# A change to a kernel

A Trainium2 kernel in raw Bass. Each change is traced through the code before it is run; then its result is given, and at the end why.

## The inputs

The reference program's inputs, by name, type and shape:

~~~text
x: float32 [2, 512, 512]
ctx_512: float32 [2, 1024, 128]
g_xattn: float32 [1]
g_ffn: float32 [1]
L0_xattn_Wq: float32 [2048, 512]
L0_xattn_w_kc_q: float32 [16, 128, 384]
L0_xattn_w_kc_kv: float32 [16, 128, 128]
L0_xattn_W_qr: float32 [16, 384, 64]
L0_xattn_W_kr: float32 [16, 128, 64]
L0_xattn_Wo: float32 [512, 2048]
L0_ffn_w1: float32 [2048, 512]
L0_ffn_g1: float32 [512]
L0_ffn_w2: float32 [2048, 512]
L0_ffn_g2: float32 [512]
L0_ffn_w3: float32 [512, 2048]
L0_ffn_g3: float32 [2048]
~~~

## The kernel

This version passes the check below. Parts that the changes do not touch are left out, as marked.

~~~python
from contextlib import ExitStack
import numpy as np
import concourse.bass as bass
from concourse import mybir
ALU = mybir.AluOpType
ACT = mybir.ActivationFunctionType
F32 = mybir.dt.float32
F32R = mybir.dt.float32r
BF16 = mybir.dt.bfloat16
FP8 = mybir.dt.float8e4
I32 = mybir.dt.int32
I16 = mybir.dt.int16
AX_X = mybir.AxisListType.X
P = 128
BATCH, SEQ, DIM = 2, 512, 512
LCTX, DC = 1024, 128
HEADS, HK, DCQ, R = 16, 128, 384, 64
FF = 2048
TOK = BATCH * SEQ
TT = TOK // P
ST = SEQ // P
LT = LCTX // P
DT = DIM // P
# ... lines 24 to 26 left out
NF = 512
WPARTS = 4
WHALF = FF // 2
# ... lines 30 to 38 left out
INV_STEP = {1: 0, 2: 1, 5: 2, 6: 3}
# ... lines 40 to 44 left out
ROUND_STEPS = {w: (5, 7) for w in range(4)}
SUM_HALVES, QUANT_HALVES, SUM_PAIRS = 6, 8, 4
SIDE = [
    {0: ("m",), 2: ("a",), 4: ("out", 3, 0), 5: ("out", 3, 1), 6: ("b", 0)},
    {0: ("b", 1), 2: ("q", 0), 4: ("out", 0, 0), 5: ("out", 0, 1)},
    {0: ("k", 0, 0), 1: ("k", 0, 1), 4: ("out", 1, 0), 5: ("out", 1, 1)},
    {0: ("k", 1, 0), 1: ("q", 1), 2: ("k", 1, 1), 4: ("out", 2, 0), 5: ("out", 2, 1)},
]
WK_AT = (1, 1)
KV1_AT = (1, 6)
def side_tasks(w, first, last):
    def wanted(task):
# ... lines 57 to 63 stand in the diff
PRO_INDEX = {t: i for i, t in enumerate(PROLOGUE_TASKS)}
LN1_GROUPS = (slice(0, 2), slice(2, 4), slice(4, 8))
def orders(first, last):
    seq = [t for w in range(4) for _, t in sorted(side_tasks(w, first, last).items())]
    skip = 2 if first else 0
    return {t: i + skip for i, t in enumerate(seq)}
def task_before(variant, w, c):
# ... lines 71 to 78 left out
HI_ORDER = {v: {t: i for i, t in enumerate([t for t in o if t[0] in HI_KINDS])} for v, o in ORDER.items()}
# ... lines 80 to 87 left out
def bank_users(first, last):
    users = []
    for w in range(4):
        side = side_tasks(w, first, last)
        for c in range(LT):
            users.append(("turn", w, c))
# ... lines 94 to 98 left out
PLACE = {v: {u: PLACE0[v] + i for i, u in enumerate(us)} for v, us in USERS.items()}
# ... lines 100 to 111 left out
def build(nc, A):
    with ExitStack() as ctx:
# ... lines 114 to 117 left out
        def sem(name):
            return ctx.enter_context(nc.semaphore(name))
        ident = sb("ident", [P, P])
        x_sb = sb("x_sb", [P, TT, DIM])
        small = sb("small", [P, 256])
        wq8 = sb("wq8", [P, 3 * WPARTS, FF], FP8)
# ... lines 124 to 140 left out
        f_w127 = small[:, 187:190]
# ... lines 142 to 150 left out
        xnT = sa("xnT", [P, DT, TOK])
# ... lines 152 to 163 left out
        a_sb = sa("a_sb", [P, DT, P])
# ... lines 165 to 170 left out
        et_hi = sa("et_hi", [P, ET_RING, NF], F32R)
        et_lo = sa("et_lo", [P, ET_RING, NF], F32R)
# ... lines 173 to 179 left out
        fs = sb("fs", [P, 64])
        identb = sb("identb", [P, P], BF16)
        qn12 = sb("qn12", [P, 2, 2, DIM], I16)
        q12T = sb("q12T", [P, 2, 2, DT, P], BF16)
# ... lines 184 to 186 left out
        sil = sb("sil", [P, 2, NF])
        h_f = sb("h_f", [P, 2, FF])
        hg = sb("hg", [P, 2, FF])
        junk_h = sb("junk_h", [P, FF])
        qn3 = sb("qn3", [P, 2, FF], I16)
        q3T = sb("q3T", [P, 2, FF // P, P], BF16)
        y_ms = fs[:, 0:8]
        y_rms = fs[:, 8:16]
        y_am = fs[:, 28:32]
        y_fac = fs[:, 32:36]
        y_deq = fs[:, 36:40]
        h_ms = fs[:, 40:42]
        h_rms = fs[:, 42:44]
        h_am4 = fs[:, 44:52]
# ... lines 201 to 206 stand in the diff
        ps_b = pst("ps_b", [P, 3, NF])
        ps_et, ps_side = ps_b[:, 0:2, :], ps_b[:, 2, :]
        ps_s4 = ps_s[:, :, :].rearrange("p a (b c) -> p (a b) c", c=NF)
        XT_BANK = (ps_s4[:, 0, :], ps_s4[:, 1, :], ps_b[:, 1, :], ps_b[:, 2, :], ps_ctx[:, :], ps_b[:, 1, :], ps_b[:, 2, :], ps_b[:, 0, :])
        KVT_BANK = (ps_s4[:, 2, :], ps_s4[:, 3, :], ps_b[:, 1, :], ps_b[:, 2, :])
        xn = E[:, 1, :, :].rearrange("p a b -> p (a b)").rearrange("p (t d) -> p t d", d=DIM)
        early = wq8[:, :, :].rearrange("p a b -> p (a b)").bitcast(F32)
        kv_raw = early[:, 0:BATCH * LCTX].rearrange("p (b l d) -> p b l d", b=BATCH, d=DC)
        rot = early[:, BATCH * LCTX:2 * BATCH * LCTX].rearrange("p (b l d) -> p b l d", b=BATCH, d=DC)
        trig = w_stage[:, 0, 0:LT * DC].rearrange("p (c l d) -> p c l d", c=2, d=DC // 2)
        ld_x = [sem("ld_x" + str(i)) for i in range(TT // 2)]
        ld_ctx, ld_trig, ld_wq = [sem("ld_ctx0"), sem("ld_ctx1")], sem("ld_trig"), sem("ld_wq")
        ld_const, ld_gate = sem("ld_const"), sem("ld_gate")
        ld_qw, ld_kr, ld_bw, ld_g, ld_g3 = (sem(n) for n in ("ld_qw", "ld_kr", "ld_bw", "ld_g", "ld_g3"))
        ld_w = [sem("ld_w0"), sem("ld_w1")]
        dve_pro, pow_done, xnt_psum, xnt_copied = (sem(n) for n in ("dve_pro", "pow_done", "xnt_psum", "xnt_copied"))
        xn_dve, xn_pool = sem("xn_dve"), sem("xn_pool")
        kv0_front, kv0_back, kv1_ready = (sem(n) for n in ("kv0_front", "kv0_back", "kv1_ready"))
        ln_var, ln_bias, rope_pool, kvlo_ready = (sem(n) for n in ("ln_var", "ln_bias", "rope_pool", "kvlo_ready"))
        kvhi_ready, kvt_psum, kvthi_ready, kvt_ready = (
            sem(n) for n in ("kvhi_ready", "kvt_psum", "kvthi_ready", "kvt_ready"))
        gate_ready, mz_zeroed = sem("gate_ready"), sem("mz_zeroed")
        side_done, side_hi, side_freed = sem("side_done"), sem("side_hi"), sem("side_freed")
        wkhi_ready, wk_ready = sem("wkhi_ready"), sem("wk_ready")
        scores_done, max_done, exp_done, inv_done, scaled = (
            sem(n) for n in ("scores_done", "max_done", "exp_done", "inv_done", "scaled"))
        et_done, ethi_done, et_split, pv_done, ctxhi_done, ctx_done = (
            sem(n) for n in ("et_done", "ethi_done", "et_split", "pv_done", "ctxhi_done", "ctx_done"))
        pool_passed, pe_passed, dve_passed, act_passed = (sem(n) for n in ("pool_passed", "pe_passed", "dve_passed", "act_passed"))
        w_taken, w_total, mean_chain, w_tanh_ready, w_tern_ready = (
            sem(n) for n in ("w_taken", "w_total", "mean_chain", "w_tanh_ready", "w_tern_ready"))
# ... lines 238 to 243 left out
        def rope_parts(eng, b, ls):
# ... lines 245 to 251 left out
            return (lambda: eng.tensor_tensor(pairs(rot, 0, half), pairs(kv_raw, half, DC), table(1, 0, half), ALU.mult),
                    lambda: eng.tensor_tensor(pairs(rot, half, DC), pairs(kv_raw, 0, half), table(1, half, DC), ALU.mult),
                    lambda: eng.tensor_tensor(pairs(kv_raw, 0, DC), pairs(kv_raw, 0, DC), table(0, 0, DC), ALU.mult),
                    lambda: eng.tensor_tensor(kv_raw[:, b, ls, :], kv_raw[:, b, ls, :], rot[:, b, ls, :], ALU.add))
        FRONT, BACK, WHOLE = slice(0, LT // 2), slice(LT // 2, LT), slice(0, LT)
        def is0(p):
            return isinstance(p, int) and p == 0
        def unit_ahead(p, w, n):
            return (p, w + n) if w + n < 4 else (p + 1, w + n - 4)
        def next_unit(p, w):
            return unit_ahead(p, w, 1)
        y_ready, yg_ready, yam_ready, yms_ready, yrms_ready, yfac_chain, q12_ready, ydeq_ready = (
            sem(n) for n in ("y_ready", "yg_ready", "yam_ready", "yms_ready", "yrms_ready",
                             "yfac_chain", "q12_ready", "ydeq_ready"))
        t12_done, q12T_ready, gate_done, up_done, sil_done, h_done, hg_done, ham_ready = (
            sem(n) for n in ("t12_done", "q12T_ready", "gate_done", "up_done", "sil_done", "h_done", "hg_done",
                             "ham_ready"))
# ... lines 269 to 275 stand in the diff
        HC = FF // NF
# ... lines 277 to 296 stand in the diff
        TURN_AT = {(3, 0): (-1, 1), (3, 2): (0, 0)}
        TURNED_AT = {(3, 0): (-1, 1), (3, 2): (0, 0)}
        GATE_UP_AT = {(3, 1): 0, (3, 3): 1, (3, 5): 2, (3, 7): 3}
        SILU_AT = {(3, 2): 0, (3, 4): 1, (3, 6): 2}
        PRODUCT_AT = {(3, 2): 0, (3, 4): 1, (3, 6): 2}
        HMAX_AT = {(3, 4): 0, (3, 6): 1}
        LN2_GROUPS = (slice(0, 2), slice(2, ST), slice(ST, 6), slice(6, TT))
        def t12_bank(t):
            return (ps_s4[:, 3, :] if isinstance(t, int) and t < 1 else ps_ctx[:, :]).bitcast(BF16)
        def x_tile(t):
            return x_sb[:, bass.ds(t, 1), :].rearrange("p o d -> p (o d)")
        def ffn_sp(sp):
# ... lines 309 to 313 left out
            with sp.Fori(0, TT) as t:
                sp.wait_ge(side_read, t + (SIDE_READ0 + 1))
                sp.dma_start(out_dram[:, bass.ds(t, 1), :], x_sb[:, bass.ds(t, 1), :]).then_inc(stored, 16)
            sp.wait_ge(stored, 16 * TT)
        def ln2_root(pool, i):
            cols = LN2_GROUPS[i]
            pool.wait_ge(ln2_var, i + 1)
            nc.gpsimd.tensor_tensor(ln2_rstd[:, cols], ln2_eps[:, cols], minus_half[:, cols], ALU.pow).then_inc(ln2_done, 1)
# ... lines 322 to 325 left out
        def normed(pool, t, k):
            if not (isinstance(t, int) and t < 0):
                pool.wait_ge(q12_ready, t + 1)
            pool.wait_ge(y_ready, t + 3)
            for i in range(2):
                nc.gpsimd.tensor_tensor(yg[:, k, i, :], y_f[:, k, :], g12[:, i, :], ALU.mult).then_inc(yg_ready, 1)
        def gain(pool, t, k, c):
            cols = slice(c * NF, (c + 1) * NF)
            if c == 0 and not (isinstance(t, int) and t < 2):
                pool.wait_ge(q3_ready, t - 1)
            pool.wait_ge(h_done, 4 * t + (c + 1))
            nc.gpsimd.tensor_tensor(hg[:, k, cols], h_f[:, k, cols], g3[:, cols], ALU.mult).then_inc(hg_done, 1)
        def hidden_root(pool, t, k):
            ms = h_ms[:, k:k + 1]
            pool.wait_ge(hms_ready, t + 1)
            pool.sem_inc(pool_passed, 1)
            nc.gpsimd.tensor_scalar(ms, ms, 1.0 / FF, RMS_EPS, ALU.mult, ALU.add).then_inc(hms_scaled, 1)
            pool.wait_ge(hms_scaled, t + 1)
            nc.gpsimd.tensor_tensor(h_rms[:, k:k + 1], ms, minus_half[:, 0:1], ALU.pow).then_inc(hrms_ready, 1)
        def ffn_pool_early(pool, t):
            if t == 1:
# ... lines 347 to 379 stand in the diff
            pe.wait_ge(q12T_ready, 2 if early and c == 1 else t + 1)
            if not (early and c < 2):
                pe.wait_ge(h_done, 4 * t + (c - 1))
            pe.sem_inc(pe_passed, 1)
            for i, done in ((0, gate_done), (1, up_done)):
                for d in range(DT):
                    last = nc.tensor.matmul(ps_s4[:, 2 * i + c % 2, :], q12T[:, k, i, d, :],
                                            wq8[:, DT * i + d, cols], start=(d == 0), stop=(d == DT - 1))
                last.then_inc(done, 1)
        def turn_rows(pe, t, k):
            pe.wait_ge(q12_ready, t + 2)
            if not (isinstance(t, int) and t < 0):
                pe.wait_ge(q12T_ready, t + 1)
            t12 = t12_bank(t).rearrange("p (i c s) -> p i c s", i=2, c=DT)
            for i in range(2):
                for d in range(DT):
                    last = nc.tensor.transpose(t12[:, i, d, :], qn12[:, 1 - k, i, d * P:(d + 1) * P].bitcast(BF16), identb[:, :])
# ... lines 397 to 406 left out
        def ffn_pe(pe):
            t3 = ps_et.rearrange("p a b -> p (a b)").bitcast(BF16).rearrange("p (a c s) -> p a c s", a=2, c=8)
            def step(t, k, mm=False, norm=False, turn=False, quant=False, out=False):
                for c in range(HC):
                    if mm:
                        gate_up(pe, t, k, c)
                    if isinstance(t, int) and t == 1 and c == 0:
                        for s in range(2):
                            pe_last_out(pe, s)
                    if turn and c == 0:
                        turn_rows(pe, t, k)
                    if out and c in T3_AT:
                        a = T3_AT.index(c)
                        if a == 0:
                            pe.wait_ge(q3_ready, t - 1)
                        pe.wait_ge(et_free, 2 * t + (a - 5 + ET_FREE0))
# ... lines 423 to 429 stand in the diff
                    for f in range(FF // P):
# ... lines 431 to 437 stand in the diff
                nc.scalar.activation(f_scr[:, 3:6], f_scr[:, 0:3], ACT.Ln).then_inc(atanh_act, 1)
            else:
                act.wait_ge(atanh_dve, 5)
                nc.scalar.activation(f_scr[:, 6:9], f_atanh, ACT.Tanh).then_inc(atanh_act, 1)
        def norm_act(act, t, k):
            act.wait_ge(ln2_bias, t + 3)
            if not (isinstance(t, int) and t < 0):
                act.wait_ge(yg_ready, 2 * t + 2)
            nc.scalar.activation(y_f[:, k, :], x_tile(t + 2), ACT.Identity, bias=small[:, bass.ds(t + 218, 1)],
                                 scale=small[:, bass.ds(t + 210, 1)]).then_inc(y_ready, 1)
        def silu(act, t, k, c):
            if c == 0:
                act.wait_ge(ydeq_ready, t + 1)
            act.wait_ge(gate_done, 4 * t + (c + 1))
            nc.scalar.activation(sil[:, c % 2, :], ps_s4[:, c % 2, :], ACT.Silu,
                                 scale=y_deq[:, 2 * k:2 * k + 1]).then_inc(sil_done, 1)
        def turned_rows(act, t, k):
            act.wait_ge(t12_done, t + 2)
            copy_act(q12T[:, 1 - k, :, :, :].rearrange("p i c s -> p (i c s)"), t12_bank(t).bitcast(I16)).then_inc(q12T_ready, 1)
        def hidden_square(act, t, k):
            if not (isinstance(t, int) and t < 1):
                act.wait_ge(hms_ready, t)
            act.wait_ge(h_done, 4 * t + 4)
            nc.scalar.activation(junk_h[:, :], h_f[:, k, :], ACT.Square, accum_out=h_ms[:, k:k + 1]).then_inc(hms_ready, 1)
        def ffn_act_early(act, w, c):
            if (w, c) in TURNED_AT:
                turned_rows(act, *TURNED_AT[w, c])
            if (w, c) in NORM_AT:
                norm_act(act, *NORM_AT[w, c])
            if (w, c) in ATANH_ACT_AT:
                atanh_act_part(act, ATANH_ACT_AT[w, c])
            if (w, c) in SILU_AT:
                silu(act, 0, 0, SILU_AT[w, c])
# ... lines 471 to 480 stand in the diff
                    if out and c in T3_AT:
# ... lines 482 to 496 stand in the diff
            ins.then_inc(ffn_chain, 1)
            dve.wait_ge(ffn_chain, chain_count[0])
        def ln2_stats(dve, i):
            tiles = range(TT)[LN2_GROUPS[i]]
            if i < 3:
                dve.wait_ge(side_freed, side_index(7, "last", ("out", i, 1)) + 1)
            else:
                dve.wait_ge(side_read, SIDE_READ0)
            for t in tiles:
                last = nc.vector.bn_stats(ln_st[:, t, :], x_sb[:, t, :])
# ... lines 507 to 511 left out
            nc.vector.tensor_scalar(ln2_eps[:, cols], ln2_mv[:, cols, 1], LN_EPS, None, ALU.add).then_inc(ln2_var, 1)
        def ln2_negbias(dve, i):
            cols = LN2_GROUPS[i]
            dve.wait_ge(ln2_done, i + 1)
            nc.vector.scalar_tensor_tensor(ln2_nbias[:, cols], ln2_mv[:, cols, 0], -1.0, ln2_rstd[:, cols], ALU.mult, ALU.mult)\
                .then_inc(ln2_bias, cols.stop - cols.start)
            link(dve, nc.vector.tensor_tensor(y_ms[:, cols], ln2_rstd[:, cols], ln2_rstd[:, cols], ALU.mult))
            link(dve, nc.vector.tensor_tensor(y_ms[:, cols], y_ms[:, cols], ln2_mv[:, cols, 1], ALU.mult))
            nc.vector.tensor_scalar(y_ms[:, cols], y_ms[:, cols], RMS_EPS, None, ALU.add).then_inc(yms_ready, 1)
        def atanh_part(dve, i):
            one_m, arg = f_scr[:, 9:12], f_scr[:, 0:3]
            if i == 0:
                nc.vector.tensor_scalar(one_m, w_mean, -1.0, 1.0, ALU.mult, ALU.add).then_inc(atanh_dve, 1)
# ... lines 525 to 527 left out
                nc.vector.tensor_scalar(f_scr[:, 15:18], w_mean, 1.0, None, ALU.add).then_inc(atanh_dve, 1)
                dve.wait_ge(atanh_dve, 3)
                nc.vector.tensor_tensor(arg, f_scr[:, 15:18], f_scr[:, 12:15], ALU.mult).then_inc(atanh_dve, 1)
            elif i == 1:
                dve.wait_ge(atanh_act, 1)
                nc.vector.tensor_scalar(f_atanh, f_scr[:, 3:6], 0.5, None, ALU.mult).then_inc(atanh_dve, 1)
                link(dve, nc.vector.tensor_tensor(f_scr[:, 15:18], f_scr[:, 15:18], one_m, ALU.mult))
                link(dve, nc.vector.reciprocal(f_scr[:, 12:15], f_scr[:, 15:18]))
            else:
                dve.wait_ge(atanh_act, 2)
                link(dve, nc.vector.tensor_tensor(f_scr[:, 6:9], w_mean, f_scr[:, 6:9], ALU.subtract))
                link(dve, nc.vector.tensor_tensor(f_scr[:, 6:9], f_scr[:, 6:9], f_scr[:, 12:15], ALU.mult))
                link(dve, nc.vector.tensor_tensor(f_atanh, f_atanh, f_scr[:, 6:9], ALU.add))
                link(dve, nc.vector.tensor_scalar(f_atanh, f_atanh, 1.0 / QMAX, None, ALU.mult))
                link(dve, nc.vector.tensor_scalar(f_w127, f_atanh, g_tanh[:, 1:2], None, ALU.mult))
        def scales(dve, am, rms, fac, chain, at):
# ... lines 544 to 546 left out
            chained(0, nc.vector.tensor_scalar(am, am, rms, 1e-4, ALU.mult, ALU.max))
            chained(1, nc.vector.reciprocal(fac, am))
            ins = nc.vector.tensor_scalar(fac, fac, rms, QMAX, ALU.mult, ALU.mult)
            chained(2, ins)
        def norm_max(dve, t, k):
            dve.wait_ge(yg_ready, 2 * t + 6)
            nc.vector.tensor_reduce(y_am[:, 2 * k:2 * k + 2], yg[:, k, :, :], AX_X, ALU.max,
                                    apply_absolute_value=True).then_inc(yam_ready, 1)
        def norm_quant(dve, t, k):
            dve.wait_ge(yrms_ready, t + 3)
            dve.wait_ge(yam_ready, t + 3)
            scales(dve, y_am[:, 2 * k:2 * k + 2], fs[:, bass.ds(t + 10, 1)], y_fac[:, 2 * k:2 * k + 2], yfac_chain, 3 * t + 6)
            if not (isinstance(t, int) and t < 0):
                dve.wait_ge(t12_done, t + 1)
            for i in range(2):
                last = nc.vector.tensor_scalar(qn12[:, k, i, :], yg[:, k, i, :], y_fac[:, 2 * k + i:2 * k + i + 1], QMAX,
                                               ALU.mult, ALU.min)
            last.then_inc(q12_ready, 1)
        def norm_deq(dve, t, k):
            if not (isinstance(t, int) and t < 0):
                dve.wait_ge(h_done, 4 * t + 4)
            nc.vector.tensor_tensor(y_deq[:, 2 * k:2 * k + 2], y_am[:, 2 * k:2 * k + 2], f_atanh[:, 0:2], ALU.mult)\
                .then_inc(ydeq_ready, 1)
        def dve_last_outs(dve):
            for s in range(2):
                dve.wait_ge(side_done, LAST_SIDE + s + 1)
                x = x_sb[:, 6 + s, :]
                nc.vector.scalar_tensor_tensor(x, ps_b[:, s % 3, :], g_tanh[:, 0:1], x, ALU.mult, ALU.add)\
                    .then_inc(side_freed if s == 0 else side_read, 1)
            dve.sem_inc(et_free, ET_FREE0)
        def product(dve, t, k, c):
            cols = slice(c * NF, (c + 1) * NF)
            if c == 0 and not (isinstance(t, int) and t < 2):
                dve.wait_ge(hms_ready, t - 1)
                dve.wait_ge(hg_done, 4 * t - 4)
            dve.wait_ge(up_done, 4 * t + (c + 1))
            dve.wait_ge(sil_done, 4 * t + (c + 1))
            nc.vector.scalar_tensor_tensor(h_f[:, k, cols], ps_s4[:, 2 + c % 2, :], y_deq[:, 2 * k + 1:2 * k + 2],
                                           sil[:, c % 2, :], ALU.mult, ALU.mult).then_inc(h_done, 1)
        def chunk_max(dve, t, k, c):
            dve.wait_ge(hg_done, 4 * t + (c + 1))
            nc.vector.tensor_reduce(h_am4[:, 4 * k + c:4 * k + c + 1], hg[:, k, c * NF:(c + 1) * NF], AX_X,
                                    ALU.max, apply_absolute_value=True).then_inc(ham_ready, 1)
        def ffn_dve_early(dve, w, c):
            at = (w, c)
            if at in STATS_AT:
                ln2_stats(dve, STATS_AT[at])
            if at in NEGBIAS_AT:
                ln2_negbias(dve, NEGBIAS_AT[at])
                if NEGBIAS_AT[at] == 0:
                    nc.vector.tensor_copy(identb[:, :], ident[:, :])
            if at in ATANH_DVE_AT:
                atanh_part(dve, ATANH_DVE_AT[at])
            if at in ROWMAX_AT:
                norm_max(dve, *ROWMAX_AT[at])
            if at in ROWQUANT_AT:
                norm_quant(dve, *ROWQUANT_AT[at])
            if at in ROWDEQ_AT:
                norm_deq(dve, *ROWDEQ_AT[at])
            if at in PRODUCT_AT:
                product(dve, 0, 0, PRODUCT_AT[at])
# ... lines 608 to 645 stand in the diff
                if norm:
                    norm_max(dve, t, k)
                if mm:
                    product(dve, t, k, 2)
                    chunk_max(dve, t, k, 1)
                    product(dve, t, k, 3)
                if norm:
                    norm_quant(dve, t, k)
                if mm:
                    chunk_max(dve, t, k, 2)
                if norm:
# ... lines 657 to 675 stand in the diff
            sp.dma_start(wkcq_s[:, :, :, :], A["wkcqT"][bass.ds(p, 1)].rearrange("o q h t k -> q (o h) t k")).then_inc(ld_qw, 16)
            sp.dma_start(wqr_s[:, :, :, :], A["wqr"][bass.ds(p, 1)].rearrange("o q h t r -> q (o h) t r")).then_inc(ld_qw, 16)
        def load_wq(sp, p):
            sp.dma_start(wq_s[:, :, :], A["wq"][bass.ds(p, 1)].rearrange("o h k d -> k (o h) d")).then_inc(ld_wq, 16)
        def load_kr(sp, p):
            sp.dma_start(wkr_s[:, :, :], A["wkr"][bass.ds(p, 1)].rearrange("o h d r -> d (o h) r")).then_inc(ld_kr, 16)
        def load_bw(sp, p):
# ... lines 683 to 709 left out
        def _(sp):
            def load_x(i):
                sp.dma_start(x_sb[:, 2 * i:2 * i + 2, :], x_dram[:, 2 * i:2 * i + 2, :]).then_inc(ld_x[i], 16)
# ... lines 713 to 719 left out
            with sp.Fori(1, 4) as p:
                sp_pair(sp, p, "mid", "sum")
            with sp.Fori(4, 7) as p:
                sp_pair(sp, p, "mid", "quant")
            sp_pair(sp, 7, "last", None)
            ffn_sp(sp)
        def pool_scale(pool, p, w, t):
# ... lines 727 to 730 left out
            nc.gpsimd.tensor_scalar(e, e, rowinv[:, k:k + 1], 1.0, ALU.mult, ALU.mult).then_inc(scaled, 1)
        def pool_unit(pool, p, w, last=False):
# ... lines 733 to 736 left out
        def pool_pair(pool, p, last=False):
            for w in range(4 - last):
                if last and w == 2:
                    ln2_root(pool, 0)
                pool_unit(pool, *next_unit(p, w), last=last and w == 2)
        @block.gpsimd
        def _(pool):
# ... lines 744 to 749 left out
            def normed_row(t):
                pool.wait_ge(ln_bias, 1 if t < ST else 2)
                nc.gpsimd.tensor_scalar(xn[:, t, :], x_sb[:, t, :], ln_rstd[:, t:t + 1], ln_nbias[:, t:t + 1],
                                        ALU.mult, ALU.add).then_inc(xn_pool, 1)
# ... lines 754 to 756 left out
            turn_a, turn_b, scale, add = rope_parts(nc.gpsimd, 0, BACK)
# ... lines 758 to 760 left out
            scale().then_inc(rope_pool, 1)
            pool.wait_ge(rope_pool, 2)
            add().then_inc(kv0_back, 1)
# ... lines 764 to 767 left out
            turn_a, turn_b, scale, add = rope_parts(nc.gpsimd, 1, WHOLE)
# ... lines 769 to 771 left out
            scale().then_inc(rope_pool, 1)
# ... lines 773 to 776 left out
            add().then_inc(kv1_ready, 1)
# ... lines 778 to 795 left out
        def side_matmuls(pe, p, variant, task, into, at=None):
# ... lines 797 to 887 left out
        def pe_pair(pe, p, variant, mean=False):
            for w in range(4):
                tasks = side_tasks(w, variant == "first", variant == "last")
                for c in range(LT):
# ... lines 892 to 895 left out
                    wait_bank(pe, p, variant, ("turn", w, c))
# ... lines 897 to 982 left out
        def copy_act(out, in_):
            return nc.scalar.activation(out, in_, ACT.Copy)
        def side_high(act, p, variant, task, bank_in, at=None):
# ... lines 986 to 998 left out
        def kv_high(act, b):
# ... lines 1000 to 1004 left out
            copy_act(kv_hi[:, b, :, :], kv_raw[:, b, :, :]).then_inc(kvhi_ready, 1)
        def wk_high(act, ready):
            act.wait_ge(ld_kr, ready)
            copy_act(wk_hi[:, :, :], wkr_s[:, :, :]).then_inc(wkhi_ready, 1)
        def exp_tile(act, p, w, t):
            act.wait_ge(max_done, 16 * p + (4 * w + t + 1))
            k = (w % 2) * ST + t
            nc.scalar.activation(E[:, w % 2, t, :], ps_s[:, t % 2, :], ACT.Exp, bias=negmax[:, k:k + 1],
                                 accum_out=rowsum[:, k:k + 1]).then_inc(exp_done, 1)
        def ctx_high(act, p, w):
            act.wait_ge(pv_done, 32 * p + (8 * w + 8))
            copy_act(ctx_hi[:, w % 2, :], ps_ctx[:, :]).then_inc(ctxhi_done, 1)
# ... lines 1017 to 1024 left out
        def tanh_half(act, p, g):
# ... lines 1026 to 1028 left out
            act.wait_ge(ld_w[half], 8 * halves_before(p, "quant") + 16 * (j + 1))
# ... lines 1030 to 1032 left out
        def act_pair(act, p, variant, mode):
            g = 0
            for w in range(4):
                for c in range(LT):
# ... lines 1037 to 1044 left out
                    copy_act(et_hi[:, c % ET_RING, :], ps_b[:, bank_of(variant, ("turn", w, c)), :]).then_inc(ethi_done, 1)
# ... lines 1046 to 1060 left out
        def _(act):
# ... lines 1062 to 1068 left out
            def kvt_high(g):
                b, half = divmod(g, 2)
                act.wait_ge(kvt_psum, g + 1)
                copy_act(kvT_hi[:, b, half * NF:(half + 1) * NF], KVT_BANK[g]).then_inc(kvthi_ready, 1)
            def xnt_copy(t):
                act.wait_ge(xnt_psum, t + 1)
                copy_act(xnT[:, :, t * P:(t + 1) * P], XT_BANK[t].rearrange("p (c s) -> p c s", c=DT)).then_inc(xnt_copied, 1)
# ... lines 1076 to 1087 left out
            for t in range(4, TT):
# ... lines 1089 to 1100 left out
            with act.Fori(1, 4) as p:
                act_pair(act, p, "mid", "sum")
            with act.Fori(4, 7) as p:
                act_pair(act, p, "mid", "quant")
            act_pair(act, 7, "last", None)
            silu(act, 0, 0, 3)
# ... lines 1107 to 1110 left out
        def side_low(dve, p, variant, task, bank_in, at=None, hi_at=None):
# ... lines 1112 to 1119 left out
            elif kind == "a":
                last = nc.vector.tensor_copy(a_sb[:, :, :].rearrange("p c r -> p (c r)"), bank_in)
            elif kind == "k":
                _, b, j = task
                cols = slice(j * NF, (j + 1) * NF)
                last = lo_part(k_lo[:, b, cols], bank_in, k_hi[:, b, cols])
            elif kind == "q":
                rows = query_rows(task)
                last = lo_part(q_lo[:, task[1], rows], bank_in[:, 0:rows.stop - rows.start], q_hi[:, task[1], rows])
            elif kind == "b":
                last = lo_part(b_lo[:, task[1], :], bank_in, b_hi[:, task[1], :])
            else:
                x = x_sb[:, 2 * task[1] + task[2], :]
                last = nc.vector.scalar_tensor_tensor(x, bank_in, g_tanh[:, 0:1], x, ALU.mult, ALU.add)
# ... lines 1134 to 1140 left out
        def max_tile(dve, p, w, t):
            dve.wait_ge(scores_done, 16 * p + (4 * w + t + 1))
            k = (w % 2) * ST + t
            nc.vector.tensor_reduce(negmax[:, k:k + 1], ps_s[:, t % 2, :], AX_X, ALU.max, negate=True).then_inc(max_done, 1)
        def inv_tile(dve, p, w, t):
            dve.wait_ge(exp_done, 16 * p + (4 * w + t + 1))
            k = (w % 2) * ST + t
            nc.vector.reciprocal(rowinv[:, k:k + 1], rowsum[:, k:k + 1]).then_inc(inv_done, 1)
# ... lines 1149 to 1151 left out
        wq8_words = wq8[:, :, :].rearrange("p a b -> p (a b)").bitcast(I32)
        def round_half(dve, p, g):
            j, half = divmod(g, 2)
            rounded = halves_before(p, "quant") - SUM_HALVES * SUM_PAIRS
            dve.wait_ge(w_tanh_ready, rounded + (g + 1))
            dve.wait_ge(w_taken, halves_before(p, "quant") + g)
            dve.sem_inc(dve_passed, 1)
            nc.vector.tensor_scalar(w_tern[:, :], w_stage[:, half, :], MAGIC, MAGIC, ALU.add, ALU.subtract, saturate=False)\
                .then_inc(w_tern_ready, 1)
            dve.wait_ge(w_tern_ready, rounded + (g + 1))
            at = p * (WPARTS * FF // 4) + (j * FF // 4 + half * WHALF // 4 - SUM_PAIRS * WPARTS * FF // 4)
            nc.vector.tensor_copy(wq8_words[:, bass.ds(at, WHALF // 4)], w_tern[:, :].bitcast(I32)).then_inc(w_taken, 1)
        def dve_pair(dve, p, variant, mode):
            g = 0
            for w in range(4):
                scores = not (variant == "last" and w == 3)
                for c in range(LT):
                    quant = c in ROUND_STEPS[w] and mode == "quant"
                    if c == CTX_STEP and w:
                        ctx_low(dve, p, w - 1)
                    elif c == CTX_STEP and variant != "first":
                        ctx_low(dve, p - 1, 3)
                    task = task_before(variant, w, c)
                    if task:
                        side_low(dve, p, variant, task, ps_b[:, bank_of(variant, task), :])
                    if c in MAX_FIRST and scores:
                        max_tile(dve, *next_unit(p, w), MAX_FIRST[c])
# ... lines 1179 to 1186 stand in the diff
                        wk_low(dve, p + 2)
                    if (w, c) == KV1_AT and variant == "first":
                        kv_low(dve, 1)
                    if quant:
                        round_half(dve, p, g)
                        g += 1
                    if variant == "last":
                        ffn_dve_early(dve, w, c)
        @block.vector
        def _(dve):
# ... lines 1197 to 1203 left out
            def stats(i):
                cols = LN1_GROUPS[i]
                for t in range(TT)[cols]:
                    if t % 2 == 0:
                        dve.wait_ge(ld_x[t // 2], 16)
                    last = nc.vector.bn_stats(ln_st[:, t, :], x_sb[:, t, :])
                link(last)
                for t in range(TT)[cols]:
                    last = nc.vector.bn_aggr(ln_mv[:, t, :], ln_st[:, t, :])
                link(last)
                nc.vector.tensor_scalar(ln_eps[:, cols], ln_mv[:, cols, 1], LN_EPS, None, ALU.add).then_inc(ln_var, 1)
            def negbias(i):
                cols = LN1_GROUPS[i]
                dve.wait_ge(pow_done, i + 1)
                nc.vector.scalar_tensor_tensor(ln_nbias[:, cols], ln_mv[:, cols, 0], -1.0, ln_rstd[:, cols], ALU.mult, ALU.mult)\
                    .then_inc(ln_bias, 1)
            def normed_row(t):
                nc.vector.tensor_scalar(xn[:, t, :], x_sb[:, t, :], ln_mv[:, t, 0:1], ln_rstd[:, t:t + 1],
                                        ALU.subtract, ALU.mult).then_inc(xn_dve, 1)
            def task(i):
                side_low(dve, 0, "first", PROLOGUE_TASKS[i], prologue_bank(i), at=i, hi_at=i - 2)
            def kvt_low(g):
                b, hf = divmod(g, 2)
                cols = slice(hf * NF, (hf + 1) * NF)
# ... lines 1228 to 1235 left out
            turn_a, turn_b, scale, add = rope_parts(nc.vector, 0, FRONT)
            turn_a()
            link(turn_b())
            link(scale())
            add().then_inc(kv0_front, 1)
# ... lines 1241 to 1255 left out
            inv_tile(dve, 0, 0, 0)
            normed_row(5)
            inv_tile(dve, 0, 0, 1)
# ... lines 1259 to 1261 left out
            inv_tile(dve, 0, 0, 2)
            inv_tile(dve, 0, 0, 3)
# ... lines 1264 to 1271 left out
            with dve.Fori(1, 4) as p:
                dve_pair(dve, p, "mid", "sum")
            dve.wait_ge(w_total, 1)
            nc.vector.tensor_reduce(w_mean, mean_psum.rearrange("p (j c) -> p j c", j=3), AX_X, ALU.add).then_inc(mean_chain, 1)
            dve.wait_ge(mean_chain, 1)
            nc.vector.tensor_scalar(w_mean, w_mean, -2.0 / (DIM * FF), None, ALU.mult).then_inc(mean_chain, 1)
            dve.wait_ge(mean_chain, 2)
            nc.vector.tensor_scalar(w_eps, w_mean, RMS_EPS, None, ALU.add).then_inc(mean_chain, 1)
            dve.wait_ge(mean_chain, 3)
            nc.vector.reciprocal(w_inv, w_eps).then_inc(mean_chain, 1)
            with dve.Fori(4, 7) as p:
# ... lines 1283 to 1320 left out
~~~

## The check

Each version is built for the chip and then run in the instruction-level simulator with its race detector on. The run must end, and the outputs must be finite and agree with the reference within bounds. A version can fail by a data race, a semaphore race, a deadlock, NaN or inf, wrong values, a read of memory that it has not written, or a refusal by the build. The simulator fills memory that was never written with NaN and refuses most reads of bytes that still belong to an earlier tile.

## Change 1, to the kernel above

~~~diff
--- before.py
+++ after.py
@@ -57,7 +57,8 @@
         before = task[:2] == ("out", 3)
         behind = task[0] in ("m", "a", "k", "q")
         return not (first and before or last and behind)
-    return {c: task for c, task in SIDE[w].items() if wanted(task)}
+    early = last and w == 3
+    return {c - early: task for c, task in SIDE[w].items() if wanted(task)}
 PROLOGUE_TASKS = [("m",), ("a",), ("k", 0, 0), ("k", 0, 1), ("q", 0, 0), ("q", 0, 1), ("q", 1), ("k", 1, 0), ("k", 1, 1)]
 CTX_BANK = 3
 PRO_BANK = (0, 1, CTX_BANK, 0, 2, 0, CTX_BANK, 0, CTX_BANK)
@@ -201,6 +202,8 @@
         h_am = fs[:, 52:54]
         h_fac = fs[:, 54:56]
         h_deq = fs[:, 56:58]
+        h_sq4 = fs[:, 58:62]
+        h_deq_last = fs[:, 62:63]
         g3 = E[:, 0, 0:2, :].rearrange("p a b -> p (a b)")
         ps_s = pst("ps_s", [P, 2, LCTX])
         ps_ctx = pst("ps_ctx", [P, NF])
@@ -269,7 +272,7 @@
         hms_ready, hms_scaled, hrms_ready, hfac_chain, q3_ready, t3_done, et_free = (
             sem(n) for n in ("hms_ready", "hms_scaled", "hrms_ready", "hfac_chain", "q3_ready",
                              "t3_done", "et_free"))
-        hdeq_ready = sem("hdeq_ready")
+        hdeq_ready, q3_half, hsq_done = sem("hdeq_ready"), sem("q3_half"), sem("hsq_done")
         mm3_done, side_read, stored, ffn_chain, atanh_dve, atanh_act, ln2_var, ln2_done, ln2_bias = (
             sem(n) for n in ("mm3_done", "side_read", "stored", "ffn_chain", "atanh_dve", "atanh_act", "ln2_var",
                              "ln2_done", "ln2_bias"))
@@ -277,20 +280,18 @@
         HCH = 4
         T3_AT = (1, 2)
         SIDE_READ0, ET_FREE0 = 1, 2
-        def ffn_steps(step, loop):
-            step(1, 1, mm=True, norm=True, turn=True, quant=True)
-            with loop(1, 3) as j:
-                for k in (0, 1):
-                    step(2 * j + k, k, mm=True, norm=True, turn=True, quant=True, out=True)
-            step(6, 0, mm=True, turn=True, quant=True, out=True)
-            step(7, 1, mm=True, quant=True, out=True)
-            step(8, 0, quant=True, out=True)
-            step(9, 1, out=True)
-        STATS_AT = {(1, 7): 0, (2, 7): 1, (3, 7): 2}
+        def ffn_steps(step):
+            for t in range(1, TT):
+                step(t, t % 2, mm=True, norm=t < TT - 2, turn=t < TT - 1, quant=True, out=t >= 2)
+        HHALF = FF // 2
+        LAST = TT - 1
+        def down_bank(t):
+            return ps_side if t < LAST - 1 else ps_s4[:, t - (LAST - 1), :]
+        STATS_AT = {(1, 7): 0, (2, 7): 1, (3, 5): 2}
         NEGBIAS_AT = {(2, 1): 0, (3, 2): 1}
         NORM_AT = {(2, 2): (-2, 0), (2, 3): (-1, 1), (3, 4): (0, 0), (3, 6): (1, 1)}
-        ROWMAX_AT = {(2, 4): (-2, 0), (2, 6): (-1, 1)}
-        ROWQUANT_AT = {(2, 5): (-2, 0), (2, 7): (-1, 1)}
+        ROWMAX_AT = {(2, 5): (-2, 0), (3, 0): (-1, 1), (3, 5): (0, 0)}
+        ROWQUANT_AT = {(2, 6): (-2, 0), (3, 1): (-1, 1), (3, 7): (0, 0)}
         ATANH_DVE_AT = {(0, 1): 0, (0, 5): 1, (1, 5): 2}
         ATANH_ACT_AT = {(0, 2): 0, (0, 6): 1}
         ROWDEQ_AT = {(2, 6): (-2, 0), (3, 0): (-1, 1)}
@@ -347,33 +348,32 @@
                 rms_root(pool, 0)
                 pool.wait_ge(ld_g, 32)
                 normed(pool, -2, 0)
+            elif t == 3:
                 normed(pool, -1, 1)
-            elif t == 3:
                 ln2_root(pool, 1)
                 rms_root(pool, 1)
         def ffn_pool(pool):
             def step(t, k, mm=False, norm=False, turn=False, quant=False, out=False):
-                if norm and not (isinstance(t, int) and t == 1):
+                if norm and t > 1:
                     normed(pool, t, k)
-                for c in range(HC if mm else 0):
+                for c in range(HC):
                     gain(pool, t, k, c)
-                if isinstance(t, int) and t == 1:
+                if t == 1:
                     ln2_root(pool, 3)
-                if mm:
-                    hidden_root(pool, t, k)
-                if isinstance(t, int) and t == 1:
+                hidden_root(pool, t, k)
+                if t == 1:
                     rms_root(pool, 3)
             pool.wait_ge(ld_g3, 16)
             gain(pool, 0, 0, 0)
             gain(pool, 0, 0, 1)
             normed(pool, 0, 0)
+            ln2_root(pool, 2)
             normed(pool, 1, 1)
             gain(pool, 0, 0, 2)
-            ln2_root(pool, 2)
             gain(pool, 0, 0, 3)
+            hidden_root(pool, 0, 0)
             rms_root(pool, 2)
-            hidden_root(pool, 0, 0)
-            ffn_steps(step, pool.Fori)
+            ffn_steps(step)
         def gate_up(pe, t, k, c):
             cols = slice(c * NF, (c + 1) * NF)
             early = isinstance(t, int) and t == 0
@@ -423,7 +423,7 @@
                         for b in range(8):
                             last = nc.tensor.transpose(t3[:, a, b, :], qn3[:, k, (8 * a + b) * P:(8 * a + b + 1) * P].bitcast(BF16), identb[:, :])
                         last.then_inc(t3_done, 1)
-                if out:
+                if out and not (isinstance(t, int) and t == LAST):
                     pe.wait_ge(et_free, 2 * t + (ET_FREE0 - 2))
                     pe.wait_ge(side_read, t + (SIDE_READ0 - 2))
                     pe.sem_inc(pe_passed, 1)
@@ -431,7 +431,35 @@
                         last = nc.tensor.matmul(ps_side, q3T[:, k, f, :], wq8[:, 2 * DT + f // 4, (f % 4) * NF:(f % 4 + 1) * NF],
                                                 start=(f == 0), stop=(f == FF // P - 1))
                     last.then_inc(mm3_done, 1)
-            ffn_steps(step, pe.Fori)
+            def turn_half(t, a):
+                pe.wait_ge(q3_half, 2 * (t - (LAST - 1)) + a + 1)
+                pe.wait_ge(et_free, 2 * t + (a - 1 + ET_FREE0))
+                for b in range(8):
+                    f = 8 * a + b
+                    last = nc.tensor.transpose(t3[:, a, b, :], qn3[:, t % 2, f * P:(f + 1) * P].bitcast(BF16), identb[:, :])
+                last.then_inc(t3_done, 1)
+            def down_half(t, a):
+                pe.wait_ge(et_free, 2 * t + (a + 1 + ET_FREE0))
+                if a == 0 and t < LAST - 1:
+                    pe.wait_ge(side_read, t + SIDE_READ0)
+                elif a == 0:
+                    pe.wait_ge(h_done, 4 * TT)
+                for f in range(8 * a, 8 * a + 8):
+                    last = nc.tensor.matmul(down_bank(t), q3T[:, t % 2, f, :], wq8[:, 2 * DT + f // 4, (f % 4) * NF:(f % 4 + 1) * NF],
+                                            start=(f == 0), stop=(f == FF // P - 1))
+                if a == 1:
+                    last.then_inc(mm3_done, 1)
+            ffn_steps(step)
+            down_half(LAST - 2, 0)
+            turn_half(LAST - 1, 0)
+            down_half(LAST - 2, 1)
+            turn_half(LAST - 1, 1)
+            down_half(LAST - 1, 0)
+            turn_half(LAST, 0)
+            down_half(LAST - 1, 1)
+            turn_half(LAST, 1)
+            down_half(LAST, 0)
+            down_half(LAST, 1)
         def atanh_act_part(act, i):
             if i == 0:
                 act.wait_ge(atanh_dve, 4)
@@ -471,10 +499,10 @@
         def ffn_act(act):
             t3 = ps_et.rearrange("p a b -> p (a b)").bitcast(I16).rearrange("p (a c) -> p a c", a=2)
             def step(t, k, mm=False, norm=False, turn=False, quant=False, out=False):
-                if norm and not (isinstance(t, int) and t == 1):
+                if norm and t > 2:
                     norm_act(act, t, k)
                 for c in range(HC):
-                    if mm:
+                    if mm and not (t < 3 and c == 0):
                         silu(act, t, k, c)
                     if turn and c == 0:
                         turned_rows(act, t, k)
@@ -482,15 +510,47 @@
                         a = T3_AT.index(c)
                         act.wait_ge(t3_done, 2 * t + (a - 3))
                         copy_act(q3T[:, k, 8 * a:8 * a + 8, :].rearrange("p c s -> p (c s)"), t3[:, a, :]).then_inc(et_free, 1)
+                    if isinstance(t, int) and t == LAST and c:
+                        square_part(c - 1)
+                if isinstance(t, int) and t == LAST:
+                    round_part(LAST - 1, 0)
+                    square_part(HC - 1)
+                    round_part(LAST - 1, 1)
+                    return
                 if quant:
                     if not (isinstance(t, int) and t < 3):
                         act.wait_ge(t3_done, 2 * t - 4)
                     act.wait_ge(hfac_chain, HCH * t)
                     nc.scalar.activation(qn3[:, 1 - k, :], hg[:, 1 - k, :], ACT.Copy, scale=h_fac[:, 1 - k:2 - k]).then_inc(q3_ready, 1)
+                if t == 1:
+                    silu(act, 2, 0, 0)
+                    norm_act(act, 2, 0)
                 if mm:
                     hidden_square(act, t, k)
+            def square_part(c):
+                if c == 0:
+                    act.wait_ge(hms_ready, LAST)
+                act.wait_ge(h_done, 4 * LAST + (c + 1))
+                nc.scalar.activation(junk_h[:, c * NF:(c + 1) * NF], h_f[:, LAST % 2, c * NF:(c + 1) * NF], ACT.Square,
+                                     accum_out=h_sq4[:, c:c + 1]).then_inc(hsq_done, 1)
+            def round_part(t, a):
+                k, cols = t % 2, slice(a * HHALF, (a + 1) * HHALF)
+                if a == 0:
+                    act.wait_ge(t3_done, 2 * t - 2)
+                    act.wait_ge(hfac_chain, HCH * (t + 1))
+                nc.scalar.activation(qn3[:, k, cols], hg[:, k, cols], ACT.Copy, scale=h_fac[:, k:k + 1]).then_inc(q3_half, 1)
+            def copy_half(t, a):
+                act.wait_ge(t3_done, 2 * t + (a + 1))
+                copy_act(q3T[:, t % 2, 8 * a:8 * a + 8, :].rearrange("p c s -> p (c s)"), t3[:, a, :]).then_inc(et_free, 1)
+            silu(act, 1, 1, 0)
             hidden_square(act, 0, 0)
-            ffn_steps(step, act.Fori)
+            ffn_steps(step)
+            copy_half(LAST - 1, 0)
+            round_part(LAST, 0)
+            copy_half(LAST - 1, 1)
+            round_part(LAST, 1)
+            copy_half(LAST, 0)
+            copy_half(LAST, 1)
         chain_count = [0]
         def link(dve, ins):
             chain_count[0] += 1
@@ -608,38 +668,48 @@
             if at in HMAX_AT:
                 chunk_max(dve, 0, 0, HMAX_AT[at])
         def ffn_dve(dve):
+            def last_deq(t):
+                return h_deq_last if t == LAST else h_deq[:, t % 2:t % 2 + 1]
+            def down_read(t):
+                dve.wait_ge(mm3_done, t + 1)
+                dve.wait_ge(hdeq_ready, t + 1)
+                x = x_sb[:, t, :]
+                nc.vector.scalar_tensor_tensor(x, down_bank(t), last_deq(t), x, ALU.mult, ALU.add).then_inc(side_read, 1)
             def hidden_scale(t, n):
                 dve.wait_ge(hrms_ready, t)
                 dve.wait_ge(ham_ready, 4 * t)
                 nc.vector.tensor_reduce(h_am[:, n:n + 1], h_am4[:, 4 * n:4 * n + 4], AX_X, ALU.max).then_inc(hfac_chain, 1)
                 dve.wait_ge(hfac_chain, HCH * t - (HCH - 1))
                 scales(dve, h_am[:, n:n + 1], h_rms[:, n:n + 1], h_fac[:, n:n + 1], hfac_chain, HCH * t - (HCH - 1))
-                if not (isinstance(t, int) and t < 2):
+                if not (isinstance(t, int) and t in (0, 1, TT)):
                     dve.wait_ge(side_read, t + (SIDE_READ0 - 2))
-                nc.vector.tensor_tensor(h_deq[:, n:n + 1], h_am[:, n:n + 1], f_w127[:, 2:3], ALU.mult).then_inc(hdeq_ready, 1)
+                deq = h_deq_last if isinstance(t, int) and t == TT else h_deq[:, n:n + 1]
+                nc.vector.tensor_tensor(deq, h_am[:, n:n + 1], f_w127[:, 2:3], ALU.mult).then_inc(hdeq_ready, 1)
             def step(t, k, mm=False, norm=False, turn=False, quant=False, out=False):
-                if isinstance(t, int) and t == 1:
-                    dve.wait_ge(ydeq_ready, 2)
-                    product(dve, 1, 1, 0)
+                if t == 1:
                     dve_last_outs(dve)
+                    hidden_scale(1, 0)
                     product(dve, 1, 1, 1)
-                    hidden_scale(1, 0)
+                    norm_max(dve, 1, 1)
                     product(dve, 1, 1, 2)
-                    norm_max(dve, 1, 1)
                     norm_quant(dve, 1, 1)
                     product(dve, 1, 1, 3)
+                    chunk_max(dve, 1, 1, 0)
+                    dve.wait_ge(ydeq_ready, 3)
+                    product(dve, 2, 0, 0)
                     ln2_stats(dve, 3)
-                    chunk_max(dve, 1, 1, 0)
+                    product(dve, 2, 0, 1)
                     chunk_max(dve, 1, 1, 1)
                     chunk_max(dve, 1, 1, 2)
                     norm_deq(dve, 1, 1)
+                    ln2_negbias(dve, 3)
                     chunk_max(dve, 1, 1, 3)
-                    ln2_negbias(dve, 3)
                     return
-                if mm:
+                if mm and t > 2:
                     dve.wait_ge(ydeq_ready, t + 1)
                     product(dve, t, k, 0)
                     product(dve, t, k, 1)
+                if mm:
                     chunk_max(dve, t, k, 0)
                 if quant:
                     hidden_scale(t, 1 - k)
@@ -657,19 +727,24 @@
                     norm_deq(dve, t, k)
                 if mm:
                     chunk_max(dve, t, k, 3)
-                if out:
+                if out and not (isinstance(t, int) and t == LAST):
                     dve.wait_ge(mm3_done, t - 1)
                     dve.wait_ge(hdeq_ready, t - 1)
                     x = x_tile(t - 2)
                     nc.vector.scalar_tensor_tensor(x, ps_side, h_deq[:, k:k + 1], x, ALU.mult, ALU.add).then_inc(side_read, 1)
             product(dve, 0, 0, 3)
-            norm_max(dve, 0, 0)
-            norm_quant(dve, 0, 0)
             ln2_negbias(dve, 2)
             chunk_max(dve, 0, 0, 2)
             norm_deq(dve, 0, 0)
+            dve.wait_ge(ydeq_ready, 2)
+            product(dve, 1, 1, 0)
             chunk_max(dve, 0, 0, 3)
-            ffn_steps(step, dve.Fori)
+            ffn_steps(step)
+            dve.wait_ge(hsq_done, HC)
+            nc.vector.tensor_reduce(h_ms[:, LAST % 2:LAST % 2 + 1], h_sq4, AX_X, ALU.add).then_inc(hms_ready, 1)
+            hidden_scale(TT, LAST % 2)
+            for t in range(LAST - 2, TT):
+                down_read(t)
         def halves_before(p, mode):
             return SUM_HALVES * p if mode == "sum" else QUANT_HALVES * p + (SUM_HALVES - QUANT_HALVES) * SUM_PAIRS
         def load_q(sp, p):
@@ -1179,8 +1254,11 @@
                     dve.wait_ge(ethi_done, 32 * p + (8 * w + c + 1))
                     lo_part(et_lo[:, c % ET_RING, :], ps_b[:, bank_of(variant, ("turn", w, c)), :], et_hi[:, c % ET_RING, :])\
                         .then_inc(et_split, 1)
-                    if c in INV_STEP and scores:
+                    late = variant == "last" and w == 2
+                    if c in INV_STEP and scores and not (late and c == 6):
                         inv_tile(dve, *next_unit(p, w), INV_STEP[c])
+                    if late and c == 5:
+                        inv_tile(dve, *next_unit(p, w), 3)
                     if c in MAX_STEP and scores:
                         max_tile(dve, *next_unit(p, w), MAX_STEP[c])
                     if (w, c) == WK_AT and variant != "last":
~~~

### Trace

1. The hunks, in order.
 - `side_tasks`: in the last pair's w=3 every task moves one column earlier.
 - `fs`: adds `h_sq4` at columns 58:62 and `h_deq_last` at 62:63 of a [P, 64] tile.
 - Semaphores `q3_half` and `hsq_done` are added.
 - `ffn_steps` becomes unrolled Python for t = 1..7. `down_bank` puts rows 6 and 7 in `ps_s4` banks 0 and 1. The stats, rowmax and rowquant tables move.
 - Pool: `normed(-1)` moves to t==3, and `ln2_root(2)` and `hidden_root(0)` move earlier.
 - PE: a tail of half turns and half down products replaces steps 8 and 9.
 - ACT: `silu(1,1,0)`, `silu(2,0,0)` and `norm_act(2)` are hoisted; row 7's square is split into four.
 - DVE: `hidden_scale(TT)`, `down_read` and early products are added.
 - `dve_pair`: the last pair's w=2 inverse for tile 3 moves from c=6 to c=5.

2. Side tasks. For w=3 `SIDE` has keys 0,1,2,4,5. With `last`, "k" and "q" drop, leaving ("out",2,0) and ("out",2,1) at 4 and 5, now 3 and 4; no key becomes -1. `STATS_AT` moves from (3,7) to (3,5), where `ln2_stats(2)` waits `side_freed` for ("out",2,1). `task_before` is left out, so the exact column of `side_low` cannot be read. In `dve_pair`, `side_low` precedes `ffn_dve_early` within a column, so a one-column shift of both ends keeps the relation, with one column to spare. `orders` sorts by column, and the order is unchanged.

3. Inverse move. At (2,5) `inv_tile` is called with `INV_STEP[5]`=2 and then with 3; c=6 is skipped. The count of `inv_done` stays four in order. Tile 3 waits `exp_done` for its exp, which needs `max_done` for that tile. `MAX_STEP` is left out; if the fourth maximum came after c=5 in DVE order, the wait would block. The maxima need the scores, and `MAX_STEP` is not printed. `INV_STEP` maps 5 to tile 2 and 6 to tile 3, and the max for c runs after the inverse at c. Nothing printed places tile 3's max after c=5, so this stays a small open risk.

4. Early DVE and Pool around w=2 and w=3. Rowmax(-2) at (2,5) waits `yg_ready` 2; rowquant(-2) is at (2,6), and `norm_deq(-2)` at (2,6) follows it in `ffn_dve_early`. Rowmax(-1) at (3,0) waits `yg_ready` 4 and is followed by deq(-1) at (3,0); `y_am` for k=1 is then scaled by rms at (3,1).
 Question: does `norm_deq` read `y_am` before `scales` rewrites it with `am*rms`, and is that a wrong value?
 `scales` sets am = max(am*rms, 1e-4) in place, and `y_deq` must use that. The old order was rowmax (2,6), rowquant (2,7), deq (3,0). The new order is rowmax (3,0), deq (3,0), rowquant (3,1), if `ROWDEQ_AT` is as printed. It is a context line, `ROWDEQ_AT = {(2, 6): (-2, 0), (3, 0): (-1, 1)}`, and hence unchanged.

5. What the t argument means in this table. `norm_max(t)` waits `yg_ready` 2t+6: t=-2 gives 2, t=-1 gives 4, so t=-2 is row 0 and t=-1 is row 1. `y_deq` k=1 is therefore row 1's factor. With deq(-1) at (3,0) it multiplies `y_am[:, 2:4]`, the raw absolute maximum of `yg` that rowmax has just produced. Then rowquant at (3,1) applies `am*rms` and the 1e-4 floor to `y_am`, and nothing recomputes `y_deq` for row 1: the next `norm_deq` with k=1 is `norm_deq(dve, 1, 1)`, for row 3.
 `ydeq_ready` reaches 2 regardless, so `silu(act, 1, 1, 0)` reads `y_deq[:, 2]` without the rms factor.

6. Whether anything orders deq(-1) correctly. `ffn_dve_early` runs in the order rowmax, rowquant, rowdeq, product within one (w, c). At (3,0): `ROWMAX_AT` holds (-1,1), `ROWQUANT_AT` holds nothing, `ROWDEQ_AT` holds (-1,1). So max(-1) is issued directly before deq(-1). `norm_max` increments `yam_ready` (to 2), but `norm_deq` waits only `h_done`, and not at all for t<0.
 The reduce writes `y_am[:, 2:4]` and the tensor_tensor reads `y_am[:, 2:4]`, adjacent on DVE with no wait between. The Trainium skill's Vector-engine page says the drain does not make a same-engine read-after-write safe: the next operation can read a stale statistic. For row 0, max is at (2,5), and at (2,6) `norm_quant` waits `yam_ready` and then deq follows; `chained` covers `scales` as far as its printed lines show.
 Before the change deq(-1) at (3,0) came after quant(-1) at (2,7), which waited `yam_ready` 2 and chained `am`. The change removes that protection.
 So this is an unordered pair on one memory, and a value fault besides.

7. First-met question: do other operations come between? At (3,0) the early function runs at the end of the column, and `STATS_AT`, `NEGBIAS_AT` and `ATANH_DVE_AT` have no (3,0). `PRODUCT_AT` starts at (3,2). Nothing lies between the reduce and the multiply. The write's completion increment, `yam_ready`, is first waited in quant at (3,1), after the multiply. `y_am` was never written on columns 2:4 earlier, since row 1 is the first user of k=1, so a stale read would take whatever those bytes held before; but a simulator executing in order sees finite bytes and its race detector flags the pair.

8. Pool order, checked for a hang. `normed(-1)` at t==3 of `ffn_pool_early` waits `q12_ready` only for t>=0 and `y_ready` 2. `ln2_root(1)` follows. DVE rowmax(-1) at (3,0) needs `normed(-1)`; the call point of t==3 lies in left-out lines, though the Pool's unit wait is what the moved inverse serves. `normed(0)` in `ffn_pool` waits `q12_ready` 1 and `y_ready` 3, both met at (2,6) and (3,4). DVE rowmax(0) at (3,5) waits `yg_ready` 6; it needs gains 0 and 1, with `h_done` 2 from products at (3,2) and (3,4). These close.

9. Tail, briefly. `down_half` for row 6 writes `ps_s4` bank 0 after `h_done` 32, the last product, and each product waited `sil_done`, so the gate banks are drained. `hsq_done` reaches 4; the reduce gives `hms_ready` 8, the Pool's `hidden_root(7)` waits 8. `hidden_scale(8)` waits `hrms_ready` 8 and `ham_ready` 32, and `h_deq_last` avoids `h_deq` column 1, held for row 5. Row 5 reads column 1 and row 6 column 0: consistent. Columns 58:63 fit in 64. In `turn_half(7,0)`, `et_free` 2*7-1+2=15 is met by `copy_half(6,0)`, counted 2 + 12 + 1. These close as well.

10. Weighing. The pair at (3,0), `norm_max(-1)` writing `y_am[:, 2:4]` and `norm_deq(-1)` reading it with no wait, is certain on every schedule and is met before the end of the run. The wrong `y_deq` for row 1 would follow if the run went on. The open point in step 3 is weaker. The forecast is a data race, with wrong values behind it.

Verdict before the run: it fails with a data race (chance of passing: 4 in 100).

### Result

The version failed with a data race.

~~~text
RaceCondition: Single-core race (core 0)
READ(fs) without proper synchronization with prior op WRITE(fs) which is DVE instruction #816, but this READ is only synchronized with DVE instructions through #813.
Prior Instruction I-6341 : DVE TensorReduce wait:S[yg_ready]>=4 out=[dt.float32@fs_set+30:[[64, 128], [1, 2]]] in=[dt.float32@yg_set+1024:[[2048, 128], [512, 2], [1, 512]]] op=AluOpType.max axis=AxisListType.X apply_absolute_value=True  update:S[yam_ready]++1
Current Instruction I-6342 : DVE TensorTensor out=[dt.float32@fs_set+38:[[64, 128], [1, 2]]] in=[dt.float32@fs_set+30:[[64, 128], [1, 2]], dt.float32@small_set+184:[[256, 128], [1, 2]]] op=AluOpType.mult  update:S[ydeq_ready]++1
~~~

## Trying a fix

Steps 4 to 6 found it: I-6341 is `norm_max(-1, 1)` writing fs columns 30:32, DVE #816; I-6342 is `norm_deq(-1, 1)` reading them, synchronized only through #813. `ROWDEQ_AT` must follow the moved `ROWQUANT_AT` to (3, 1), as row 0's dequantizing factor already does.

~~~diff
--- before.py
+++ after.py
@@ -295,5 +295,5 @@
         ATANH_DVE_AT = {(0, 1): 0, (0, 5): 1, (1, 5): 2}
         ATANH_ACT_AT = {(0, 2): 0, (0, 6): 1}
-        ROWDEQ_AT = {(2, 6): (-2, 0), (3, 0): (-1, 1)}
+        ROWDEQ_AT = {(2, 6): (-2, 0), (3, 1): (-1, 1)}
         TURN_AT = {(3, 0): (-1, 1), (3, 2): (0, 0)}
         TURNED_AT = {(3, 0): (-1, 1), (3, 2): (0, 0)}
~~~

At (3, 1) `norm_quant` waits `yam_ready` 2 and its likely chained scaling of `y_am` ends before `norm_deq` reads it, which cures order and value. `ydeq_ready` still goes 1, 2, 3; its second count is first needed after the last pair's columns, so no hang should follow. The risk is another fault hidden behind this one, in the left-out step tables, the moved `inv_tile` or the unrolled tail, none of which the stopped run fully tested. Chance of passing: 82 in 100.

The patched version passed the check.

The run confirms that the race is gone and that the later columns and the tail pass the check; the patched version was not run on a chip. The patch cures the fault in order and in value, and gives up only the earlier place of row 1's `norm_deq`. A wait on `yam_ready` at (3, 0) would have mended the order alone. That `scales` finishes `y_am` in time was a guess at left-out lines, marked likely; the pass agrees with it.

## Why change 1 failed

The deciding rule comes from the Trainium skill's Vector-engine page: issue order on DVE does not make a read after a write safe, and a [P,1] reduce result used as the next operation's scalar operand has been measured stale. Here the result is two columns wide and is read as a tensor operand; by the same rule the multiply could read a stale maximum on trn2. Before the change, `norm_quant` at (2,7) stood between the reduce and the multiply and held the wait on the reduce. The move also put the multiply before the in-place scaling of `y_am`, so a wait alone would leave row 1's `y_deq` without the rms factor; that wrong value was not seen in a run, since the run stopped at the race.

The trace in hindsight. The forecast was right, and by the real cause. Step 6 decided it.

Step 2 is false in "a one-column shift of both ends": the tasks move one column (5 to 4), but stats moves two, (3,7) to (3,5), so the gap falls from two columns to one.

Step 5's second fault, `y_deq` for row 1 without rms, is real in the code, was not run by itself, and is absent from the patched version. Step 3 rested on the left-out `MAX_STEP`, step 2 on `task_before` and step 8 on left-out Pool call points; the patched version's pass settles those doubts, and the tail of step 9, for the check.

To carry over. When a schedule table moves a producer and the consumer that carries the wait, check every other table entry that reads the same tile, since an entry left in place may now run before that wait and before the in-place update.
